# Earlier residual store after the attention projection, and a reordered layer-norm start in the lookup feed-forward (all engines)

A Trainium2 kernel in raw Bass, reviewed for correctness before it was run.

## The reference

~~~python
import numpy as np
import jax
import jax.numpy as jnp
def _softmax(x, axis=-1):
    return jax.nn.softmax(x, axis=axis)
def _gelu(x):
    return jax.nn.gelu(x, approximate=True)
def _silu(x):
    return jax.nn.silu(x)
def _sigmoid(x):
    return jax.nn.sigmoid(x)
def _layernorm(x, axis=-1, eps=1e-05):
    m = jnp.mean(x, axis=axis, keepdims=True)
    v = jnp.var(x, axis=axis, keepdims=True)
    return (x - m) / jnp.sqrt(v + eps)
def _scatter_add(tgt, idx, src, axis=0):
    return tgt.at[idx].add(src)
def _segment_sum(src, seg, n):
    return jax.ops.segment_sum(src, seg, n)
kernel_name = 'mk_seq_preln_d2_jaxref_r4_2d83eb'
def setup_inputs(seed: int=0):
    np.random.seed(seed)
    _w = jnp.asarray
    def _L0_attn_setup():
        import jax, jax.numpy as jnp
        import numpy as np
        D_MODEL = 512
        N_HEADS = 16
        HEAD_DIM = D_MODEL // N_HEADS
        B, T = (2, 512)
        key = jax.random.key(seed)
        ks = jax.random.split(key, 9)
        s = 0.02
        x = jax.random.normal(ks[0], (B, T, D_MODEL), dtype=jnp.float32)
        Wq = jax.random.normal(ks[1], (N_HEADS, D_MODEL, HEAD_DIM), dtype=jnp.float32) * s
        bq = jax.random.normal(ks[2], (N_HEADS, HEAD_DIM), dtype=jnp.float32) * s
        Wk = jax.random.normal(ks[3], (N_HEADS, D_MODEL, HEAD_DIM), dtype=jnp.float32) * s
        bk = jax.random.normal(ks[4], (N_HEADS, HEAD_DIM), dtype=jnp.float32) * s
        Wv = jax.random.normal(ks[5], (N_HEADS, D_MODEL, HEAD_DIM), dtype=jnp.float32) * s
        bv = jax.random.normal(ks[6], (N_HEADS, HEAD_DIM), dtype=jnp.float32) * s
        Wo = jax.random.normal(ks[7], (D_MODEL, D_MODEL), dtype=jnp.float32) * s
        bo = jax.random.normal(ks[8], (D_MODEL,), dtype=jnp.float32) * s
        return {'x': x, 'Wq': Wq, 'bq': bq, 'Wk': Wk, 'bk': bk, 'Wv': Wv, 'bv': bv, 'Wo': Wo, 'bo': bo}
    _L0_attn_in = _L0_attn_setup()
    def _L0_ffn_setup():
        import jax, jax.numpy as jnp
        import numpy as np
        TOP_K = 8
        def _masked_routing(router_logits):
            T, E = router_logits.shape
            sel_w, sel_e = jax.lax.top_k(router_logits, TOP_K)
            sel_w = jax.nn.softmax(sel_w.astype(jnp.float32), axis=1)
            rows = jnp.arange(T)[:, None]
            masked = jnp.zeros((T, E), dtype=jnp.float32).at[rows, sel_e].set(sel_w)
            count = jnp.zeros((E,), dtype=jnp.int32).at[sel_e.reshape(-1)].add(1)
            return (masked, count)
        key = jax.random.key(seed)
        k1, k2, k3, k4, k5 = jax.random.split(key, 5)
        B, S, H, E, I = (1, 512, 512, 32, 192)
        return {'hidden_states': jax.random.normal(k1, (B, S, H), dtype=jnp.float32), 'gate_w': jax.random.normal(k2, (E, H), dtype=jnp.float32) * H ** (-0.5), 'w_gate_proj': jax.random.normal(k3, (E, I, H), dtype=jnp.float32) * H ** (-0.5), 'w_up_proj': jax.random.normal(k4, (E, I, H), dtype=jnp.float32) * H ** (-0.5), 'w_down_proj': jax.random.normal(k5, (E, H, I), dtype=jnp.float32) * I ** (-0.5)}
    _L0_ffn_in = _L0_ffn_setup()
    def _L1_attn_setup():
        import jax, jax.numpy as jnp
        import numpy as np
        D_MODEL = 512
        D_STATE = 64
        D_HEAD = 64
        EXPAND = 2
        CHUNK = 64
        D_INNER = EXPAND * D_MODEL
        N_HEADS = D_INNER // D_HEAD
        PARAM_DIM = 1 + 2 * D_STATE
        def _ssd(a, Bm, Cm, X, Q):
            nb, l = a.shape
            ds = Bm.shape[-1]
            dh = X.shape[-1]
            nc = l // Q
            la = jnp.log(a).reshape(nb, nc, Q)
            cs = jnp.cumsum(la, axis=-1)
            Bc = Bm.reshape(nb, nc, Q, ds)
            Cc = Cm.reshape(nb, nc, Q, ds)
            Xc = X.reshape(nb, nc, Q, dh)
            tri = jnp.tril(jnp.ones((Q, Q), bool))
            L = jnp.where(tri, jnp.exp(cs[..., :, None] - cs[..., None, :]), 0.0)
            scores = jnp.einsum('znid,znjd->znij', Cc, Bc) * L
            y_diag = jnp.einsum('znij,znjh->znih', scores, Xc)
            decay_states = jnp.exp(cs[..., -1:] - cs)
            states = jnp.einsum('znj,znjd,znjh->zndh', decay_states, Bc, Xc)
            A_chunk = jnp.exp(cs[..., -1])
            def step(S, inp):
                Ac, st = inp
                S_prev = S
                return (Ac[:, None, None] * S + st, S_prev)
            S0 = jnp.zeros((nb, ds, dh), a.dtype)
            _, S_prev = jax.lax.scan(step, S0, (A_chunk.T, jnp.moveaxis(states, 1, 0)))
            S_prev = jnp.moveaxis(S_prev, 0, 1)
            y_inter = jnp.einsum('znid,zndh,zni->znih', Cc, S_prev, jnp.exp(cs))
            return (y_diag + y_inter).reshape(nb, l, dh)
        key = jax.random.key(seed)
        k0, k1, k2, k3 = jax.random.split(key, 4)
        x = jax.random.normal(k0, (1, 1024, D_MODEL), jnp.float32)
        w_in = jax.random.normal(k1, (2 * D_INNER, D_MODEL), jnp.float32) * 0.02
        w_param = jax.random.normal(k2, (N_HEADS * PARAM_DIM, D_MODEL), jnp.float32) * 0.02
        w_out = jax.random.normal(k3, (D_MODEL, D_INNER), jnp.float32) * 0.02
        return {'x': x, 'w_in': w_in, 'w_param': w_param, 'w_out': w_out}
    _L1_attn_in = _L1_attn_setup()
    def _L1_ffn_setup():
        import jax, jax.numpy as jnp
        import numpy as np
        HIDDEN = 512
        INTER = 1376
        LUT_SIZE = 16
        def _ghost_linear(x, idx, lut):
            w = lut[idx]
            return jnp.einsum('bsh,oh->bso', x, w)
        key = jax.random.key(seed)
        k_x, k_lut, k_g, k_u, k_d = jax.random.split(key, 5)
        x = jax.random.normal(k_x, (2, 1024, HIDDEN), dtype=jnp.float32)
        lut = jax.random.normal(k_lut, (LUT_SIZE,), dtype=jnp.float32) * 0.02
        gate_idx = jax.random.randint(k_g, (INTER, HIDDEN), 0, LUT_SIZE, dtype=jnp.int32)
        up_idx = jax.random.randint(k_u, (INTER, HIDDEN), 0, LUT_SIZE, dtype=jnp.int32)
        down_idx = jax.random.randint(k_d, (HIDDEN, INTER), 0, LUT_SIZE, dtype=jnp.int32)
        return {'x': x, 'lut': lut, 'gate_idx': gate_idx, 'up_idx': up_idx, 'down_idx': down_idx}
    _L1_ffn_in = _L1_ffn_setup()
    _d = {'L0_attn_x': _L0_attn_in['x'], 'L0_attn_Wq': _L0_attn_in['Wq'], 'L0_attn_bq': _L0_attn_in['bq'], 'L0_attn_Wk': _L0_attn_in['Wk'], 'L0_attn_bk': _L0_attn_in['bk'], 'L0_attn_Wv': _L0_attn_in['Wv'], 'L0_attn_bv': _L0_attn_in['bv'], 'L0_attn_Wo': _L0_attn_in['Wo'], 'L0_attn_bo': _L0_attn_in['bo'], 'L0_ffn_gate_w': _L0_ffn_in['gate_w'], 'L0_ffn_w_gate_proj': _L0_ffn_in['w_gate_proj'], 'L0_ffn_w_up_proj': _L0_ffn_in['w_up_proj'], 'L0_ffn_w_down_proj': _L0_ffn_in['w_down_proj'], 'L1_attn_w_in': _L1_attn_in['w_in'], 'L1_attn_w_param': _L1_attn_in['w_param'], 'L1_attn_w_out': _L1_attn_in['w_out'], 'L1_ffn_lut': _L1_ffn_in['lut'], 'L1_ffn_gate_idx': _L1_ffn_in['gate_idx'], 'L1_ffn_up_idx': _L1_ffn_in['up_idx'], 'L1_ffn_down_idx': _L1_ffn_in['down_idx']}
    _x0 = _d['L0_attn_x']
    _d['L0_attn_x'] = jax.random.normal(jax.random.fold_in(jax.random.key(seed), 1), (2, 1024, 512), dtype=_x0.dtype)
    del _x0
    return _d
def reference(L0_attn_x, L0_attn_Wq, L0_attn_bq, L0_attn_Wk, L0_attn_bk, L0_attn_Wv, L0_attn_bv, L0_attn_Wo, L0_attn_bo, L0_ffn_gate_w, L0_ffn_w_gate_proj, L0_ffn_w_up_proj, L0_ffn_w_down_proj, L1_attn_w_in, L1_attn_w_param, L1_attn_w_out, L1_ffn_lut, L1_ffn_gate_idx, L1_ffn_up_idx, L1_ffn_down_idx):
    def _L0_attn_ref(x, Wq, bq, Wk, bk, Wv, bv, Wo, bo):
        import jax, jax.numpy as jnp
        import numpy as np
        D_MODEL = 512
        N_HEADS = 16
        HEAD_DIM = D_MODEL // N_HEADS
        B, T = (2, 512)
        Bn, Tn, C = x.shape
        H, _, D = Wq.shape
        scale = D ** (-0.5)
        q = jnp.einsum('btc,hcd->bhtd', x, Wq) + bq[None, :, None, :]
        k = jnp.einsum('btc,hcd->bhtd', x, Wk) + bk[None, :, None, :]
        v = jnp.einsum('btc,hcd->bhtd', x, Wv) + bv[None, :, None, :]
        scores = jnp.einsum('bhtd,bhsd->bhts', q, k) * scale
        neg = jnp.finfo(scores.dtype).min
        causal = jnp.triu(jnp.full((Tn, Tn), neg, dtype=scores.dtype), k=1)
        probs = jax.nn.softmax(scores + causal, axis=-1)
        y = jnp.einsum('bhts,bhsd->bhtd', probs, v)
        y = y.transpose(0, 2, 1, 3).reshape(Bn, Tn, H * D)
        return y @ Wo + bo
    def _L0_ffn_ref(hidden_states, gate_w, w_gate_proj, w_up_proj, w_down_proj):
        import jax, jax.numpy as jnp
        import numpy as np
        TOP_K = 8
        def _masked_routing(router_logits):
            T, E = router_logits.shape
            sel_w, sel_e = jax.lax.top_k(router_logits, TOP_K)
            sel_w = jax.nn.softmax(sel_w.astype(jnp.float32), axis=1)
            rows = jnp.arange(T)[:, None]
            masked = jnp.zeros((T, E), dtype=jnp.float32).at[rows, sel_e].set(sel_w)
            count = jnp.zeros((E,), dtype=jnp.int32).at[sel_e.reshape(-1)].add(1)
            return (masked, count)
        B, S, H = hidden_states.shape
        x = hidden_states.reshape(-1, H)
        router_logits = x @ gate_w.T
        masked_w, _count = _masked_routing(router_logits)
        g = jnp.einsum('th,eih->tei', x, w_gate_proj)
        u = jnp.einsum('th,eih->tei', x, w_up_proj)
        h = jax.nn.silu(g) * u
        h = h * masked_w[:, :, None]
        out = jnp.einsum('tei,ehi->th', h, w_down_proj)
        return out.reshape(B, S, H)
    def _L1_attn_ref(x, w_in, w_param, w_out):
        import jax, jax.numpy as jnp
        import numpy as np
        D_MODEL = 512
        D_STATE = 64
        D_HEAD = 64
        EXPAND = 2
        CHUNK = 64
        D_INNER = EXPAND * D_MODEL
        N_HEADS = D_INNER // D_HEAD
        PARAM_DIM = 1 + 2 * D_STATE
        def _ssd(a, Bm, Cm, X, Q):
            nb, l = a.shape
            ds = Bm.shape[-1]
            dh = X.shape[-1]
            nc = l // Q
            la = jnp.log(a).reshape(nb, nc, Q)
            cs = jnp.cumsum(la, axis=-1)
            Bc = Bm.reshape(nb, nc, Q, ds)
            Cc = Cm.reshape(nb, nc, Q, ds)
            Xc = X.reshape(nb, nc, Q, dh)
            tri = jnp.tril(jnp.ones((Q, Q), bool))
            L = jnp.where(tri, jnp.exp(cs[..., :, None] - cs[..., None, :]), 0.0)
            scores = jnp.einsum('znid,znjd->znij', Cc, Bc) * L
            y_diag = jnp.einsum('znij,znjh->znih', scores, Xc)
            decay_states = jnp.exp(cs[..., -1:] - cs)
            states = jnp.einsum('znj,znjd,znjh->zndh', decay_states, Bc, Xc)
            A_chunk = jnp.exp(cs[..., -1])
            def step(S, inp):
                Ac, st = inp
                S_prev = S
                return (Ac[:, None, None] * S + st, S_prev)
            S0 = jnp.zeros((nb, ds, dh), a.dtype)
            _, S_prev = jax.lax.scan(step, S0, (A_chunk.T, jnp.moveaxis(states, 1, 0)))
            S_prev = jnp.moveaxis(S_prev, 0, 1)
            y_inter = jnp.einsum('znid,zndh,zni->znih', Cc, S_prev, jnp.exp(cs))
            return (y_diag + y_inter).reshape(nb, l, dh)
        b, l, _ = x.shape
        xr = x @ w_in.T
        inp, res = (xr[..., :D_INNER], xr[..., D_INNER:])
        params = (x @ w_param.T).reshape(b, l, N_HEADS, PARAM_DIM)
        dt = jax.nn.softplus(params[..., 0])
        a = jnp.exp(-dt)
        Bp = params[..., 1:1 + D_STATE]
        Cp = params[..., 1 + D_STATE:]
        nb = b * N_HEADS
        y = _ssd(a.reshape(nb, l), Bp.reshape(nb, l, D_STATE), Cp.reshape(nb, l, D_STATE), inp.reshape(nb, l, D_HEAD), CHUNK)
        y = y.reshape(b, l, D_INNER)
        out = y * jax.nn.silu(res)
        return out @ w_out.T
    def _L1_ffn_ref(x, lut, gate_idx, up_idx, down_idx):
        import jax, jax.numpy as jnp
        import numpy as np
        HIDDEN = 512
        INTER = 1376
        LUT_SIZE = 16
        def _ghost_linear(x, idx, lut):
            w = lut[idx]
            return jnp.einsum('bsh,oh->bso', x, w)
        gate = _ghost_linear(x, gate_idx, lut)
        up = _ghost_linear(x, up_idx, lut)
        h = jax.nn.silu(gate) * up
        return _ghost_linear(h, down_idx, lut)
    x = L0_attn_x
    x = x + _L0_attn_ref(_layernorm(x, axis=-1), L0_attn_Wq, L0_attn_bq, L0_attn_Wk, L0_attn_bk, L0_attn_Wv, L0_attn_bv, L0_attn_Wo, L0_attn_bo)
    x = x + _L0_ffn_ref(_layernorm(x, axis=-1), L0_ffn_gate_w, L0_ffn_w_gate_proj, L0_ffn_w_up_proj, L0_ffn_w_down_proj)
    x = x + _L1_attn_ref(_layernorm(x, axis=-1), L1_attn_w_in, L1_attn_w_param, L1_attn_w_out)
    x = x + _L1_ffn_ref(_layernorm(x, axis=-1), L1_ffn_lut, L1_ffn_gate_idx, L1_ffn_up_idx, L1_ffn_down_idx)
    return x
_drawn_inputs = setup_inputs
def setup_inputs(seed=0):
    import zlib
    import numpy as np
    out = dict(_drawn_inputs(seed))
    spreads = {}
    factors = {'L0_attn_Wq': 7.226,
     'L0_attn_bq': 8.0,
     'L0_attn_Wk': 7.872,
     'L0_attn_bk': 8.0,
     'L0_attn_bv': 3.985}
    for name, (base, spread) in spreads.items():
        noise = np.random.default_rng([zlib.crc32(name.encode()), seed]).standard_normal(out[name].shape)
        drawn = base * np.exp(spread * noise) if base else spread * noise
        out[name] = jnp.asarray(drawn.astype(out[name].dtype))
    for name, factor in factors.items():
        out[name] = (out[name] * factor).astype(out[name].dtype)
    return out
~~~

## The kernel before

This version passed the check below.

Parts that the change does not touch are left out, as marked.

~~~python
import math
import concourse.bass as bass
from concourse import mybir
from collections import namedtuple
from contextlib import ExitStack
F32 = mybir.dt.float32
I32 = mybir.dt.int32
ALU = mybir.AluOpType
ACT = mybir.ActivationFunctionType
AX = mybir.AxisListType
P = 128
N_TOK = 2048
D = 512
KD = D // P
TILES = N_TOK // P
GROUP = 512
GROUPS = N_TOK // GROUP
LN_EPS = 1e-5
INTER = 1376
JT = -(-INTER // P)
LUT = 16
F32R = mybir.dt.float32r
BF16 = mybir.dt.bfloat16
F16 = mybir.dt.float16
HEADS = 16
DH = D // HEADS
BATCH = 2
T = N_TOK // BATCH
TB = T // P
SCALE = DH ** -0.5
NEG = -1.0e30
def semaphores(ctx, nc):
# ... lines 33 to 38 left out
    def sem(name):
        taken.append(nc.alloc_semaphore(name))
        return taken[-1]
    return sem
QUARTERS = 4
# ... lines 44 to 46 left out
def load_tokens(nc, x_in, x_res, ident):
    x_loaded = [nc.alloc_semaphore(f"x_loaded{q}") for q in range(QUARTERS)]
    with ExitStack() as ctx:
        ident_zeroed = ctx.enter_context(nc.semaphore("ident_zeroed"))
# ... lines 51 to 61 left out
EARLY = KD - 1
EARLY_HEADS = EARLY * (P // DH)
EARLY_ROWS = EARLY_HEADS * (P // HEADS)
SUM_W = N_TOK // (P // HEADS)
CHUNKS_A_GROUP = GROUP // SUM_W
# ... lines 67 to 81 left out
def attention(nc, block, sem, x_in, x_res, x_loaded, ident, w, b_qk, b_v, wo, bo, w_raw, w_split):
    qk = {n: nc.dram_tensor(f"{n}_parts", (HEADS, 2, DH, 2 * BATCH + 1, GROUP), F32).ap()[:, :, :, :2 * BATCH, :].rearrange("h a d (s b) t -> h a d s b t", s=2) for n in "qk"}
    with ExitStack() as ctx:
        v_rows = ctx.enter_context(nc.sbuf_tensor("v_rows", [P, TILES, D], F32))
        yT = nc.dram_tensor("yT", (HEADS, DH, N_TOK), F32).ap()
        all_sums = nc.dram_tensor("prob_sums", (HEADS, N_TOK), F32).ap()
        HALF, HB = T // 2, TB // 2
        sems = norm_and_project(nc, block, sem, x_in, x_res, x_loaded, ident, w, b_qk, b_v, bo, qk, v_rows)
        sb = lambda n, s, dt=F32: ctx.enter_context(nc.sbuf_tensor(n, s, dt))
# ... lines 91 to 117 left out
def norm_and_project(nc, block, sem, x_in, x_res, x_loaded, ident, w, b_qk, b_v, bo, qk, v_rows):
    MT = 2 * D // P
    HT = P // DH
    PS = 4
    BUFS = 3
    XB = 2
    SUB = GROUP // P
    PAIR = 2
    PAIRS_OF_TILES = TILES // PAIR
    STAGES = 4
    STEPS = [(g, m) for g in range(GROUPS - 1) for m in range(MT)] + [(GROUPS - 1, half * MT // 2 + m) for m in range(MT // 2) for half in range(2)]
    V_EVERY = len(STEPS) // TILES
    PIECES = [(c, k) for c in (0, 2, 1) for k in range(KD)]
    FIRST_HEADS = (GROUPS - 1) * MT + 5
    UNITS = [unit for n in range(MT) for unit in ([("qk", n)] if n % V_EVERY < V_EVERY - 1 else [("qk", n), ("v", n // V_EVERY)])]
    assert len(UNITS) == TILES - SUB and BATCH * T == N_TOK
    with ExitStack() as ctx:
        sb = lambda n, s, dt=F32: ctx.enter_context(nc.sbuf_tensor(n, s, dt))
# ... lines 136 to 142 left out
        ps_x = [ctx.enter_context(nc.psum_tensor(f"a_ps_x{b}", [P, KD, P], F32)) for b in range(2)]
        ps = [ctx.enter_context(nc.psum_tensor(f"qk_ps{i}", [P, GROUP], F32)) for i in range(PS)]
        ps_v = [ctx.enter_context(nc.psum_tensor(f"v_ps{i}", [P, D], F32)) for i in range(2)]
# ... lines 146 to 240 left out
        def _(act):
            def deviations(p):
                act.wait_ge(var_done, p + 1)
                nc.scalar.activation(std[:, pair(p)], var_eps[:, pair(p)], ACT.Sqrt).then_inc(std_done, 1)
# ... lines 245 to 257 left out
            for p in range(2):
                deviations(p)
            for i in range(SUB):
                high_w(i)
                high_x(i)
                if i == 1:
                    deviations(2)
            for n in range(KD, 2 * KD):
                high_w(n)
            act.wait_ge(bias_loaded, 32)
            for u, (kind, n) in enumerate(UNITS):
# ... lines 269 to 271 left out
                if u % PAIR == 1 and u // PAIR + 3 < PAIRS_OF_TILES:
                    deviations(u // PAIR + 3)
                if 1 <= u <= KD:
                    high_w(2 * KD + u - 1)
# ... lines 276 to 278 left out
        def _(dve):
            def pair_moments(p):
# ... lines 281 to 288 left out
                nc.vector.tensor_scalar_add(var_eps[:, pair(p)], mv[:, pair(p), 1], LN_EPS).then_inc(var_done, 1)
            def normalize(i):
                p = i // PAIR
                if i % PAIR == 0:
# ... lines 293 to 313 left out
            for i in range(SUB + 1):
                normalize(i)
                if i > 0:
                    low_x(i - 1)
# ... lines 318 to 320 left out
            for u, (kind, n) in enumerate(UNITS):
# ... lines 322 to 324 left out
                if i + 1 < TILES:
                    normalize(i + 1)
                if kind == "qk":
                    low_qk(n)
# ... lines 329 to 345 left out
def attend(nc, block, sem, projected, own, qk, v_rows, yT, all_sums, w_raw, w_split, raw, parts_of, wo, wo_hi, wo_lo, wo_split, q_st, k_st,
           v_pair, probs, y_st, raw_wo, neg_max, both_max, max_cols, ident, ident_r, ident_bf, mask, mask_T, marks, warm):
    E = 2
    BODIES = HEADS // E
    HALF = T // 2
    HB = TB // 2
    CHUNKS = [(s, max(s * P, t0), t0 + HALF - max(s * P, t0)) for t0 in range(0, T, HALF) for s in range((t0 + HALF) // P)]
    LOWER = [(a, tb, 0, (tb + 1) * P) for a in range(BATCH) for tb in reversed(range(HB))]
    UPPER = [(a, tb, c, min(HALF, (tb + 1) * P - c)) for c in range(0, T, HALF) for a in range(BATCH) for tb in reversed(range(HB, TB))]
    ROWS = LOWER + UPPER
    NCH = len(CHUNKS)
    N_LOW = len(LOWER)
    N_Q_UP = N_LOW + BATCH * HB
    PER_UNIT = BATCH * NCH
    RING = 4
    Q_BUFS = 3
    BUFS = 3
    VW = DH + 1
    COL = 64
    K_QK = 3 * DH
    GU, DN = W_GU, W_RAW - W_GU
    ONES, FROM_POOL, CONSTS = E, 8, 4
    assert E == 2 and len(ROWS) == PER_UNIT and NCH == 12 and N_LOW == 8 and EXPERTS == 2 * HEADS
    with ExitStack() as ctx:
        (raw_gu, raw_dn), (gu_parts, dn_parts) = raw, parts_of
        pb = lambda n, w: ctx.enter_context(nc.psum_tensor(n, [P, w], F32))
# ... lines 372 to 796 left out
def project_and_route(nc, block, sem, attended, x_res, ident, x_hi, x_lo, xn, gate_wT, gw, x_rows, weight, chosen, zeros, acc, acc_ready, pads_ready):
    SUB = GROUP // P
    STEPS = [(g, k) for g in range(GROUPS) for k in range(KD)]
    ORDER = [0, 2, 1, 3]
    HT = P // DH
    Y_BUFS, BUFS, OUTS = len(attended.y), EARLY, 5
    LAST = GROUPS - 1
# ... lines 804 to 809 left out
    with ExitStack() as ctx:
        sb = lambda n, s: ctx.enter_context(nc.sbuf_tensor("m_ln_" + n, s, F32))
        stats, mv, stage = sb("stats", [P, TILES, 6]), sb("mv", [P, TILES, 2]), sb("stage", [P, KD, EXPERTS])
        var_eps, std, rstd, shift = [sb(n, [P, TILES]) for n in ("var_eps", "std", "rstd", "shift")]
        ps_n = [ctx.enter_context(nc.psum_tensor(f"o_ps_n{b}", [P, GROUP], F32)) for b in range(BUFS)]
        ps_o = [ctx.enter_context(nc.psum_tensor(f"o_ps_o{b}", [P, D], F32)) for b in range(OUTS)]
        ps_x = [t[:, :].rearrange("p (k t) -> p k t", k=KD) for t in ps_n]
        TAKEN, TERMS = -3.0e38, 2
# ... lines 818 to 822 left out
        routed, copied, turned, taken, top_found, shift_found, rest_found, zeroed, joined = [
            sem("r_" + n) for n in ("routed", "copied", "turned", "taken", "top_found", "shift_found", "rest_found", "zeroed", "terms_joined")]
        step_done, product, added = [sem("o_" + n) for n in ("step_done", "product", "added")]
        stats_done, aggregated, var_done, std_done, rstd_done, shift_ready, xn_ready, transposed, x_hi_done, x_lo_done, rows_stored = [
            sem("m_ln_" + n) for n in ("stats_done", "aggregated", "var_done", "std_done", "rstd_done", "shift_ready", "xn_ready", "transposed",
                                       "hi_done", "lo_done", "rows_stored")]
        gw_loaded, gw_hi_done, gw_lo_done = sem("gw_loaded"), sem("gw_hi_done"), sem("gw_lo_done")
        of_group = lambda g: slice(g * SUB, (g + 1) * SUB)
        toks = lambda i: slice(i * P, (i + 1) * P)
        @block.sync
        def _(sp):
            sp.dma_start(attended.sums_b[late_rows, :], all_sums[EARLY_HEADS:, :].rearrange("h (a t) -> (h a) t", t=SUM_W)).then_inc(sums_loaded[2], 16)
            for n, (q, k) in list(enumerate(STEPS))[Y_BUFS:]:
                g = ORDER[q]
                sp.wait_ge(y_ready, n - Y_BUFS + 1)
                heads = yT[k * HT:(k + 1) * HT, :, g * GROUP:(g + 1) * GROUP].rearrange("h d t -> (h d) t")
                sp.dma_start(y[n % Y_BUFS], heads).then_inc(loaded[n % Y_BUFS], 16)
                if n == Y_BUFS:
                    sp.dma_start(stage[:, :, :], gate_wT.rearrange("(k p) e -> p k e", p=P)).then_inc(gw_loaded, 16)
            for i in range(TILES):
                sp.wait_ge(xn_ready, i + 1)
                sp.dma_start(x_rows[toks(of_tile(i)), :D], xn[:, i, :]).then_inc(rows_stored, 16)
            sp.wait_ge(zeroed, 1)
            sp.dma_start(x_rows[N_TOK:, :], zeros[:, :ROW_W]).then_inc(pads_ready, 16)
            sp.dma_start(acc[0][:N_TOK, :].rearrange("(n p) d -> p n d", p=P), x_res[:, :, :]).then_inc(acc_ready, 16)
            sp.dma_start(acc[0][N_TOK:, :], zeros[:, :D]).then_inc(acc_ready, 16)
            for a in range(D // P):
                sp.dma_start(acc[1].rearrange("(p n) d -> p (n d)", p=P)[:, a * PADDED:(a + 1) * PADDED], zeros[:, :]).then_inc(acc_ready, 16)
        @block.gpsimd
        def _(pool):
            pool.wait_ge(transposed, TILES)
            pool.wait_ge(rows_stored, 16 * TILES)
            pool.memset(zeros[:, :], 0.0).then_inc(zeroed, 1)
        @block.tensor
        def _(pe):
            def spread_inverse(n):
                g, k = STEPS[n]
                if n >= BUFS:
                    pe.wait_ge(lo_done, n - BUFS + 1)
                rows = early_rows if k < EARLY else late_rows
                if k == 0:
                    pe.wait_ge(chunk_taken, (2 * g + 1) * 2 * CHUNKS_A_GROUP)
# ... lines 865 to 869 left out
            def project_tile(n, s):
                g, k = STEPS[n]
                i = g * SUB + s
                if k == 0 and i >= OUTS:
                    pe.wait_ge(added, i - OUTS + 1)
                for m, (yt, w) in enumerate([(y_hi, wo_hi), (y_lo, wo_hi), (y_hi, wo_lo)]):
                    last = nc.tensor.matmul(ps_o[i % OUTS][:, :], yt[n % BUFS][:, s * P:(s + 1) * P], w[:, k, :], start=(k == 0 and m == 0), stop=(k == KD - 1 and m == 2))
# ... lines 877 to 887 left out
            def scores(q):
                group = slice(ORDER[q] * GROUP, (ORDER[q] + 1) * GROUP)
                pe.wait_ge(x_lo_done, (q + 1) * SUB)
                if q == 0:
                    pe.wait_ge(gw_lo_done, 1)
                    pe.wait_ge(added, TILES)
                nc.tensor.matmul(ps_T[q][:TERMS * EXPERTS, :], gw[:, 0, :], x_hi[:, 0, group], start=True, stop=False)
                for k in range(KD):
# ... lines 896 to 928 left out
        def _(act):
            def take_chunks(q, rows):
# ... lines 931 to 933 left out
                mark_chunks(nc, inverse, rows, ORDER[q], attended.in_chunk, of_chunk[q % 2], chunk_taken)
            def deviations(g):
                act.wait_ge(var_done, g + 1)
                nc.scalar.activation(std[:, of_group(g)], var_eps[:, of_group(g)], ACT.Sqrt).then_inc(std_done, 1)
            def normalize(i):
                act.wait_ge(shift_ready, i // SUB + 1)
                nc.scalar.activation(xn[:, i, :], x_res[:, of_tile(i), :], ACT.Identity, bias=shift[:, i:i + 1], scale=rstd[:, i:i + 1]).then_inc(xn_ready, 1)
# ... lines 941 to 951 left out
            for n, (group, at) in list(enumerate(STEPS))[EARLY:]:
# ... lines 953 to 967 left out
                if at == 0 and group >= 2:
                    deviations(group - 2)
                if at >= 2 and group >= 2:
                    for i in range(2):
                        normalize((group - 2) * SUB + (at - 2) * 2 + i)
            deviations(LAST - 1)
            for i in range(TILES):
                act.wait_ge(transposed, i + 1)
                nc.scalar.copy(x_hi[:, :, toks(of_tile(i))], ps_x[i % BUFS]).then_inc(x_hi_done, 1)
                if i < SUB:
                    normalize((LAST - 1) * SUB + i)
                if i == SUB:
                    deviations(LAST)
                if SUB < i <= 2 * SUB:
                    normalize(LAST * SUB + i - SUB - 1)
                if i in (2 * SUB, 3 * SUB):
                    take_scores(i // SUB - 2)
# ... lines 985 to 995 left out
        def _(dve):
# ... lines 997 to 1003 left out
            def add(g):
                for s in range(SUB):
                    i = g * SUB + s
                    dve.wait_ge(product, i + 1)
                    nc.vector.tensor_tensor(x_res[:, of_tile(i), :], ps_o[i % OUTS][:, :], x_res[:, of_tile(i), :], ALU.add).then_inc(added, 1)
            def tile_stats(i):
                dve.wait_ge(added, i + 1)
                nc.vector.bn_stats(stats[:, i, :], x_res[:, of_tile(i), :]).then_inc(stats_done, 1)
            def moments(g):
                dve.wait_ge(stats_done, (g + 1) * SUB)
                for i in range(g * SUB, (g + 1) * SUB):
                    nc.vector.bn_aggr(mv[:, i, :], stats[:, i, :]).then_inc(aggregated, 1)
                dve.wait_ge(aggregated, (g + 1) * SUB)
                nc.vector.tensor_scalar_add(var_eps[:, of_group(g)], mv[:, of_group(g), 1], LN_EPS).then_inc(var_done, 1)
            def scales(g):
                dve.wait_ge(std_done, g + 1)
                nc.vector.reciprocal(rstd[:, of_group(g)], std[:, of_group(g)]).then_inc(rstd_done, 1)
# ... lines 1021 to 1036 left out
            for n, (g, k) in list(enumerate(STEPS))[EARLY:]:
# ... lines 1038 to 1043 left out
                if k == 0 and g >= 2:
                    moments(g - 2)
                if k == 1 and g > 0:
                    add(g - 1)
                if k == 1 and g >= 2:
                    scales(g - 2)
                if k >= 2 and g > 0:
                    for i in range(2):
# ... lines 1052 to 1055 left out
            low_part(len(STEPS) - 1)
            moments(LAST - 1)
            add(LAST)
            scales(LAST - 1)
            for i in range(TILES):
                low_x(i)
                if i < SUB:
                    tile_stats(LAST * SUB + i)
                if i == SUB - 1:
                    moments(LAST)
                if i == SUB + 1:
                    scales(LAST)
                if i == SUB + 2:
                    nc.vector.tensor_reduce(join[:, :], ident[:, :].rearrange("p (b e) -> p e b", e=EXPERTS), AX.X, ALU.add).then_inc(joined, 1)
# ... lines 1070 to 1074 left out
EXPERTS = 32
TOP_K = 8
INTER_E = 192
REST_E = INTER_E - P
W_GU = KD * 2 * INTER_E
REST_W = D
W_RAW = W_GU + D + REST_W
HALF_W = W_GU + D
W_EXPERT = 2 * HALF_W + REST_W
PAD = 2
GU_ROW, DN_ROW = 2 * INTER_E + PAD, D + PAD
GU_ROWS, DN_ROWS = 2 * KD, 3
SLOT = GU_ROWS * GU_ROW + DN_ROWS * DN_ROW
SLOTS = P
BLOCKS = 160
PER_EXPERT = N_TOK // SLOTS
ROW_W = D + EXPERTS
RING = 6
LOOKUP = 516
LOOKUPS = 3 * INTER * D // P // LOOKUP
EARLY_LOOKUPS = 10
PADDED = N_TOK + P
BLOCK_COLS = 2
assert BLOCKS >= N_TOK * TOP_K // SLOTS + EXPERTS - 1 and BLOCKS <= BLOCK_COLS * P
U, X_TURNS = 16, 16
# ... lines 1100 to 1109 left out
def load_expert(nc, sp, j, block_meta, w_split, ring, gate_up_loaded, down_loaded, free=None):
    NB = BLOCK_COLS * P
    EXPERT_AT, RING_AT, NEW_AT = 0, NB, 2 * NB
    W_UP, DN_AT = 2 * INTER_E, GU_ROWS * GU_ROW
# ... lines 1114 to 1124 left out
def mixture_of_experts(nc, attention_block, block, sem, attended, x_res, ident, gate_wT, w_split, lut, idx, w_ffn, shared_block):
    x_rows = nc.dram_tensor("x_rows", (PADDED, ROW_W), F32).ap()
    acc = [nc.dram_tensor(f"expert_sum{b}", (PADDED, D), F32).ap() for b in range(2)]
    meta = nc.dram_tensor("block_meta", (3, BLOCK_COLS * P), I32).ap()
    acc_ready, pads_ready = [nc.alloc_semaphore(n) for n in ("acc_ready", "x_pads_ready")]
    with ExitStack() as ctx:
        sb = lambda n, s, dt=F32: ctx.enter_context(nc.sbuf_tensor(n, s, dt))
# ... lines 1132 to 1135 left out
        gu_loaded, dn_loaded = [[nc.alloc_semaphore(f"m_{n}_loaded{b}") for b in range(U)] for n in ("gate_up", "down")]
        with ExitStack() as first:
            sb_f = lambda n, s: first.enter_context(nc.sbuf_tensor(n, s, F32R))
            x_hi, x_lo = sb_f("m_x_hi", [P, KD, N_TOK]), sb_f("m_x_lo", [P, KD, N_TOK])
            gw = sb_f("gate_w_parts", [P, KD, 2 * EXPERTS])
            xn = xg[:, :TILES * D].rearrange("p (n d) -> p n d", n=TILES)
            project_and_route(nc, block, sem, attended, x_res, ident, x_hi, x_lo, xn, gate_wT, gw, x_rows, weight, chosen, zeros, acc, acc_ready, pads_ready)
            attention_block.close()
        ring = sb("m_ring", [P, RING * SLOT], F32R)
        dispatch(nc, weight, chosen, x_rows, meta, block_meta, token_of, pads_ready, shared, ring, w_split, gu_loaded, dn_loaded)
        sums_ready = experts(nc, x_res, ident, x_rows, acc, block_meta, token_of, w_split, acc_ready, lut, idx, w_ffn, xg, ring, gu_loaded, dn_loaded, shared_block)
    return acc, sums_ready
def dispatch(nc, weight, chosen, x_rows, meta, block_meta, token_of, pads_ready, shared, ring, w_split, gu_loaded, dn_loaded):
    E, C, RT, B = EXPERTS, BLOCK_COLS, 8, 4
    PAIR = 2
    PAIRS = TOP_K // PAIR
    assert N_TOK <= 2048 and max(BLOCKS, SLOTS) <= 2048
    with ExitStack() as ctx:
        sb = lambda n, s, dt=F32: ctx.enter_context(nc.sbuf_tensor("d_" + n, s, dt))
# ... lines 1155 to 1170 left out
        ps_rank, ps_count, ps_token = [ctx.enter_context(nc.psum_tensor("d_ps_" + n, s, F32)) for n, s in (("rank", [P, TILES, E]), ("count", [P, E]), ("token", [P, BLOCKS]))]
# ... lines 1172 to 1180 left out
        CONSTANTS = 9
# ... lines 1182 to 1322 left out
def experts(nc, x_res, ident, x_rows, acc, block_meta, token_of, w_split, acc_ready, lut, idx, w_ffn, xg_all, ring, gu_loaded, dn_loaded, shared_block):
    TURNS = 8
    BODIES = BLOCKS // U
    NB = BLOCK_COLS * P
    EXPERT_AT, RING_AT = 0, NB
    GU_HI, GU_LO, DN_AT = 0, KD * GU_ROW, GU_ROWS * GU_ROW
    DN_HI, DN_LO, DN_REST = [DN_AT + n * DN_ROW for n in range(DN_ROWS)]
    W_UP = 2 * INTER_E
    STEPS = 19
    assert BLOCKS % U == 0 and BODIES == EARLY_LOOKUPS and LUT == 16
    with ExitStack() as ctx:
        sb = lambda n, s, dt=F32: ctx.enter_context(nc.sbuf_tensor("m_" + n, s, dt))
# ... lines 1335 to 1343 left out
        pb = lambda n, s: [ctx.enter_context(nc.psum_tensor(f"m_ps_{n}{b}", s, F32)) for b in range(2)]
        ps_x, ps_u, ps_h, ps_y = pb("x", [P, KD, P]), pb("u", [P, 512]), pb("h", [P, 2, 2 * P]), pb("y", [P, D])
        sem = lambda n: nc.alloc_semaphore("m_" + n)
# ... lines 1347 to 1367 left out
        def _(pool):
            LAG = 12
# ... lines 1370 to 1375 left out
            def scatter(j):
                pool.wait_ge(y_done, j + 1)
                if j >= 2:
                    pool.wait_ge(scattered[(j - 2) % TURNS], (j - 2) // TURNS * 16 + 16)
                pool.indirect_dma_start(acc[j % 2], rows_at(j), y[j % TURNS], None,
                                        bounds_check=PADDED - 1, oob_is_err=True, compute_op=ALU.add).then_inc(scattered[j % TURNS], 16)
            pool.wait_ge(acc_ready, 16 * (2 + D // P))
            for j in range(BLOCKS + LAG):
                if j < BLOCKS:
# ... lines 1385 to 1449 left out
        def _(act):
# ... lines 1451 to 1491 left out
            load_idx(0)
            act.wait_ge(acc_ready, 16 * (2 + D // P))
            split_x(0, 0)
            for b in range(U):
# ... lines 1496 to 1582 left out
STATE = 64
DHEAD = 64
S_HEADS = 16
D_INNER = S_HEADS * DHEAD
M_TILES = S_HEADS + S_HEADS // 2 + D_INNER // P
CHUNK_TOK = P // S_HEADS
CHUNKS = N_TOK // CHUNK_TOK
SEQ_TOK = N_TOK // 2 // S_HEADS
STEPS = SEQ_TOK // CHUNK_TOK
SEQS = 4
S_TOK = SEQS * SEQ_TOK
S_GROUPS = N_TOK // S_TOK
GATE_TILE = S_HEADS + S_HEADS // 2
HALVES = 2
HALF_TOK = S_TOK // HALVES
rows_of = lambda half: slice(half * STATE, (half + 1) * STATE)
STATE_WORDS = 2 * CHUNKS + CHUNKS // 2 + P + TILES * D + S_HEADS * HALF_TOK
Scanned = namedtuple("Scanned", "block gated_done all_gated o_done all_out o_added added_until project_last add_last")
def state_space(nc, x_res, ident, expert_sums, w_proj, w_dt, w_out, lut, idx, w_ffn, sums_ready, shared_block, last_block):
    proj = nc.dram_tensor("proj", (M_TILES, P, N_TOK), F32).ap()
    z_dram = nc.dram_tensor("z_dt", (S_HEADS, N_TOK), F32).ap()
    cs_dram = nc.dram_tensor("log_decay", (CHUNKS, P), F32).ap()
    with ExitStack() as ctx:
        sb = lambda n, s: ctx.enter_context(nc.sbuf_tensor(n, s, F32))
# ... lines 1607 to 1612 left out
        bx_loaded, c_loaded, gate_loaded, cs_loaded = [[nc.alloc_semaphore(f"{n}_loaded{b}") for b in range(2)] for n in ("bx", "c", "gate", "cs")]
# ... lines 1614 to 1628 left out
def project(nc, x_res, expert_sums, second, w_dt, w_proj, proj, ident, z_dram, cs_dram, csT, decay, a_chunk, mask, lut, idx, w_ffn, first_loads, sums_ready, shared_block):
    H = CHUNKS // P
    SUB = GROUP // P
    XB = 4
    PAIR = 2
    PAIRS_OF_TILES = TILES // PAIR
    B_TILES = S_HEADS
    PAIRS_OF_LOOKUPS = (LOOKUPS - EARLY_LOOKUPS) // 2
    BEHIND = 2
    ADDED_BY_VECTOR = 2
    assert EARLY_LOOKUPS % 2 == 0 and PAIRS_OF_LOOKUPS + BEHIND <= M_TILES // 2
    with ExitStack() as ctx:
        sb = lambda n, s, dt=F32: ctx.enter_context(nc.sbuf_tensor(n, s, dt))
# ... lines 1642 to 1654 left out
        ps = [ctx.enter_context(nc.psum_tensor(f"s_ps{g}", [P, GROUP], F32)) for g in range(GROUPS)]
        shared = [ctx.enter_context(nc.psum_tensor(f"s_shared{b}", [P, 2 * 512], F32)) for b in range(2)]
# ... lines 1657 to 1843 left out
        def _(act):
            for b in range(2):
                act.sem_inc(stored[b], 16)
            def deviations(p):
                act.wait_ge(var_done, p + 1)
                nc.scalar.activation(std[:, pair(p)], var_eps[:, pair(p)], ACT.Sqrt).then_inc(std_done, 1)
# ... lines 1850 to 1852 left out
            def take_out(m, b, g, func):
                act.wait_ge(product, m * GROUPS + g + 1 + 2 * GROUPS)
                nc.scalar.activation(out[b][:, of_group(g)], ps[g][:, :], func).then_inc(out_done, 1)
            def normalize(i):
                act.wait_ge(shift_ready, i // PAIR + 1)
                if i >= XB:
# ... lines 1859 to 1861 left out
            nc.scalar.copy(dt_hi[:, :, :], dt_raw[:, :, :]).then_inc(dt_hi_done, 1)
            deviations(0)
            for i in range(PAIR):
                normalize(i)
            for i in range(TILES):
                act.wait_ge(transposed, i + 1)
                nc.scalar.copy(x_hi[:, :, toks(i)], ps_x[i % 2]).then_inc(x_hi_done, 1)
                if i % PAIR == 0 and i // PAIR + 1 < PAIRS_OF_TILES:
                    deviations(i // PAIR + 1)
                if i + PAIR < TILES:
                    normalize(i + PAIR)
                g, past = divmod(i, SUB)
                if g > 0 and past == 1:
# ... lines 1875 to 1896 left out
        def _(dve):
# ... lines 1898 to 1921 left out
            def low_part(i):
                dve.wait_ge(x_hi_done, i + 1)
                nc.vector.tensor_tensor(x_lo[:, :, toks(i)], ps_x[i % 2], x_hi[:, :, toks(i)].bitcast(F32), ALU.subtract).then_inc(x_lo_done, 1)
            def scales(p):
                dve.wait_ge(std_done, p + 1)
                nc.vector.reciprocal(rstd[:, pair(p)], std[:, pair(p)]).then_inc(rstd_done, 1)
# ... lines 1928 to 1931 left out
            for p in range(2):
# ... lines 1933 to 1935 left out
                if p == 0:
                    scales(0)
            for i in range(TILES):
                p = i // PAIR
                if i % PAIR == 0 and p + 1 < PAIRS_OF_TILES:
                    scales(p + 1)
                low_part(i)
                if p + 2 < PAIRS_OF_TILES:
# ... lines 1944 to 1977 left out
            LEVELS = LUT // 2 + 11
# ... lines 1979 to 2012 left out
def scan(nc, last_block, x_res, ident, proj, cs_dram, csT, decay, a_chunk, mask, w_out, bx0, cs0, c0, bx_loaded, c_loaded, gate_loaded, cs_loaded):
    N_POS = S_TOK * S_HEADS
    TT = S_TOK // P
    KO = D_INNER // P
    NC = SEQS * STEPS
    PER_HALF = SEQS // HALVES
    LINKS = STEPS - 1
    BODIES = S_GROUPS // 2
    with ExitStack() as ctx:
        sb = lambda n, s: ctx.enter_context(nc.sbuf_tensor(n, s, F32))
# ... lines 2023 to 2035 left out
        pb = lambda n, w=512: ctx.enter_context(nc.psum_tensor(n, [P, w], F32))
# ... lines 2037 to 2311 left out
def lut_feed_forward(nc, scanned, x_res, ident, w_ffn, out):
    RUNS = 2 * GROUPS
    SUB = GROUP // P
    BODIES = (JT - 1) // 2
    PARTS = 3
    LAST_ROWS = INTER - (JT - 1) * P
# ... lines 2318 to 2322 left out
    with ExitStack() as ctx:
        sb = lambda n, s, dt=F32: ctx.enter_context(nc.sbuf_tensor(n, s, dt))
# ... lines 2325 to 2330 left out
        w_hi, w_lo = [w_hi0, sb("f_w_hi1", [P] + w_parts, F32R)], [w_lo0, sb("f_w_lo1", [P] + w_parts, F32R)]
        raw = [sb(f"f_raw{b}", [P] + w_parts) for b in range(2)]
        silu, h = [sb(f"f_silu{b}", [P, GROUP]) for b in range(2)], [sb(f"f_h{b}", [P, GROUP]) for b in range(2)]
        h_hi, h_lo = [sb(f"f_h_hi{b}", [P, GROUP], F32R) for b in range(2)], [sb(f"f_h_lo{b}", [P, GROUP], F32R) for b in range(2)]
        x_hi, x_lo = sb("f_x_hi", [P, KD, N_TOK], F32R), sb("f_x_lo", [P, KD, N_TOK], F32R)
        by_k = lambda w: w.rearrange("p (k i) -> p k i", i=P)
        ps_o = [ctx.enter_context(nc.psum_tensor(f"f_ps_o{s}", [P, D], F32)) for s in range(SUB)]
        ps_g, ps_u = [[ctx.enter_context(nc.psum_tensor(f"f_ps_{c}{b}", [P, GROUP], F32)) for b in range(2)] for c in "gu"]
        sem = nc.alloc_semaphore
        loaded = [sem(f"f_loaded{b}") for b in range(2)]
        stored = sem("out_stored")
        w_hi_done, w_lo_done, up_done, silu_done, h_done, hi_done, lo_done, down_done, added = [
            sem("f_" + n) for n in ("w_hi_done", "w_lo_done", "up_done", "silu_done", "h_done", "hi_done", "lo_done", "down_done", "added")]
        stats_done, aggregated, var_done, std_done, rstd_done, xn_ready, transposed, x_hi_done, x_lo_done, first_loaded, first_hi_done, first_lo_done = [
            sem("f_ln_" + n) for n in ("stats_done", "aggregated", "var_done", "std_done", "rstd_done", "xn_ready", "transposed", "hi_done", "lo_done",
                                       "first_loaded", "first_hi_done", "first_lo_done")]
        block = scanned.block
        AHEAD, TURNED_BEHIND = 3, 2
        tiles_of = lambda g: range(g * SUB, (g + 1) * SUB)
        turned = [t[:, :].rearrange("p (k t) -> p k t", k=KD) for t in ps_o]
        toks_of = lambda i: slice(i * P, (i + 1) * P)
        group_of = lambda q: slice(q * SUB, (q + 1) * SUB)
        runs_of = lambda final: GROUPS if final else RUNS
        rows_of = lambda it: LAST_ROWS if isinstance(it, int) and it == BODIES else P
        @block.sync
        def _(sp):
            def load(j, b, rows):
                sp.wait_ge(w_lo_done, j + 1)
                for part, w in ((0, gate), (1, up)):
                    dst = raw[b][:, part, :].rearrange("p (k i) -> p k i", i=P)[:, :, :rows]
                    sp.dma_start(dst, w[:, :, bass.ds(j * P, rows)]).then_inc(loaded[b], 16)
                sp.dma_start(raw[b][:rows, 2, :], down[bass.ds(j * P, rows), :]).then_inc(loaded[b], 16)
            sp.wait_ge(scanned.gated_done, scanned.all_gated)
            for part, w in ((0, gate), (1, up)):
                sp.dma_start(by_k(first[:, part, :]), w[:, :, :P]).then_inc(first_loaded, 16)
# ... lines 2366 to 2373 left out
            for i in range(TILES):
                sp.wait_ge(added, SUB + BODIES * RUNS * SUB + i + 1)
                sp.dma_start(out_rows[:, i, :], x_res[:, i, :]).then_inc(stored, 16)
            sp.wait_ge(stored, 16 * TILES)
# ... lines 2378 to 2383 left out
        def _(pe):
# ... lines 2385 to 2392 left out
            def first_up(r):
                pe.wait_ge(x_lo_done, (r + 1) * SUB)
                pe.wait_ge(h_done, r + 1)
                for ps, part in ((ps_g, 0), (ps_u, 1)):
# ... lines 2397 to 2404 left out
                    if part == 0:
                        for i in tiles_of(r + 1):
                            turn(i)
                last.then_inc(up_done, 1)
            def up_product(it, r):
                n, b, g, r2, rows = it * RUNS + r, r // GROUPS % 2, r % GROUPS, r % 2, rows_of(it)
                if g == 0:
                    pe.wait_ge(w_lo_done, it * 2 + r // GROUPS + 3)
                if isinstance(n, int) and n == AHEAD:
                    pe.wait_ge(x_lo_done, TILES)
                pe.wait_ge(h_done, n + 1)
# ... lines 2416 to 2421 left out
            def down_product(it, r):
# ... lines 2423 to 2427 left out
                for s in range(SUB):
                    pe.wait_ge(added, n * SUB + s + 1)
                    toks = slice(s * P, (s + 1) * P)
                    terms = [(h_hi[r2], w_hi[b]), (h_lo[r2], w_hi[b]), (h_hi[r2], w_lo[b])]
# ... lines 2432 to 2444 left out
            for part, project in enumerate(scanned.project_last):
                if part == TURNED_BEHIND:
                    for i in tiles_of(0):
                        turn(i)
                project(pe)
            for r in range(AHEAD):
                first_up(r)
            body(0, False, AHEAD)
            with pe.Fori(1, BODIES - 1) as it:
                body(it, False)
# ... lines 2455 to 2461 left out
        def _(act):
# ... lines 2463 to 2476 left out
            def body(it, final):
                for r in range(runs_of(final)):
                    silu_of(it, r)
                    high_h(it, r)
                    if r % GROUPS < PARTS and not final:
                        split_next(split_hi, it, r)
            def deviations(q):
                act.wait_ge(var_done, q + 1)
                nc.scalar.activation(std[:, group_of(q)], var_eps[:, group_of(q)], ACT.Sqrt).then_inc(std_done, 1)
            def high_x(i):
                act.wait_ge(transposed, i + 1)
                nc.scalar.copy(x_hi[:, :, toks_of(i)], turned[i % SUB][:, :, :]).then_inc(x_hi_done, 1)
            act.sem_inc(w_hi_done, PARTS)
            deviations(0)
            act.wait_ge(first_loaded, 16 * PARTS)
            for part in range(PARTS):
                nc.scalar.copy(w_hi[0][:, part, :], first[:, part, :]).then_inc(first_hi_done, 1)
            for i in tiles_of(0):
                high_x(i)
            for r in range(AHEAD):
                deviations(r + 1)
                for i in tiles_of(r + 1):
                    high_x(i)
                silu_of(0, r)
                if r < 2:
                    high_h(0, r)
            for r in range(RUNS):
                if r >= AHEAD:
                    silu_of(0, r)
                if r >= 2:
                    high_h(0, r)
                if r % GROUPS < PARTS:
                    split_next(split_hi, 0, r)
            with act.Fori(1, BODIES - 1) as it:
                body(it, False)
            body(BODIES - 1, False)
            body(BODIES, True)
        @block.vector
        def _(dve):
            dve.sem_inc(h_done, 2)
            dve.sem_inc(added, SUB)
            dve.sem_inc(w_lo_done, 3)
            def split_lo(j, loads, b, part, rows):
# ... lines 2520 to 2523 left out
            def add_run(it, r):
                n = it * RUNS + r
                dve.wait_ge(down_done, n + 3)
                for s in range(SUB):
                    i = (r % GROUPS) * SUB + s
                    nc.vector.tensor_tensor(x_res[:, i, :], ps_o[s][:, :], x_res[:, i, :], ALU.add).then_inc(added, 1)
            def hidden(it, r):
                rows = rows_of(it)
# ... lines 2532 to 2537 left out
            def body(it, final):
# ... lines 2539 to 2546 left out
                add_run(it, runs - 1)
            def moments(q):
                for i in tiles_of(q):
                    nc.vector.bn_stats(stats[:, i, :], x_res[:, i, :]).then_inc(stats_done, 1)
                dve.wait_ge(stats_done, (q + 1) * SUB)
                for i in tiles_of(q):
                    nc.vector.bn_aggr(mv[:, i, :], stats[:, i, :]).then_inc(aggregated, 1)
                dve.wait_ge(aggregated, (q + 1) * SUB)
                nc.vector.tensor_scalar_add(var_eps[:, group_of(q)], mv[:, group_of(q), 1], LN_EPS).then_inc(var_done, 1)
            def scales(q):
                dve.wait_ge(std_done, q + 1)
                nc.vector.reciprocal(rstd[:, group_of(q)], std[:, group_of(q)]).then_inc(rstd_done, 1)
                dve.wait_ge(rstd_done, q + 1)
            def normalize(i):
                if i >= SUB:
                    dve.wait_ge(transposed, i - SUB + 1)
                nc.vector.tensor_scalar(xn[:, i % SUB, :], x_res[:, i, :], mv[:, i, 0:1], rstd[:, i:i + 1], ALU.subtract, ALU.mult).then_inc(xn_ready, 1)
            def low_x(i):
                dve.wait_ge(x_hi_done, i + 1)
                nc.vector.tensor_tensor(x_lo[:, :, toks_of(i)], turned[i % SUB][:, :, :], x_hi[:, :, toks_of(i)].bitcast(F32), ALU.subtract).then_inc(x_lo_done, 1)
            moments(0)
            scales(0)
            for i in tiles_of(0):
                normalize(i)
            moments(1)
            scanned.add_last[0](dve)
            for i in tiles_of(0):
                low_x(i)
            scales(1)
            for i in tiles_of(1):
                normalize(i)
            scanned.add_last[1](dve)
            for r in range(AHEAD):
                if r > 0:
                    scales(r + 1)
                    for i in tiles_of(r + 1):
                        normalize(i)
                if r + 2 < GROUPS:
                    moments(r + 2)
                for i in tiles_of(r + 1):
                    low_x(i)
                hidden(0, r)
                if r < 2:
                    low_h(0, r)
            for r in range(RUNS):
                if r > 0:
                    add_run(0, r - 1)
                if r >= AHEAD:
                    hidden(0, r)
                if r >= 2:
                    low_h(0, r)
                if r % GROUPS < PARTS:
                    split_next(split_lo, 0, r)
            add_run(0, RUNS - 1)
            with dve.Fori(1, BODIES - 1) as it:
                body(it, False)
            body(BODIES - 1, False)
            body(BODIES, True)
def build_program(nc, t, out):
    with ExitStack() as ctx:
        x_res = ctx.enter_context(nc.sbuf_tensor("x_res", [P, TILES, D], F32))
        ident = ctx.enter_context(nc.sbuf_tensor("ident", [P, P], F32))
        w_ffn = nc.dram_tensor("w_ffn", (LOOKUPS, P, LOOKUP), F32).ap()
        x_loaded = load_tokens(nc, t["x"], x_res, ident)
        w_split = nc.dram_tensor("w_split", (EXPERTS, P, W_EXPERT), F32).ap()
# ... lines 2612 to 2655 left out
def kernel(**inputs):
# ... lines 2657 to 2660 left out
    t = {n: nc.dram_tensor(n, a.shape, mybir.dt.from_np(a.dtype), kind="ExternalInput").ap() for n, a in arrays.items()}
    out = nc.dram_tensor("out", (N_TOK, D), F32, kind="ExternalOutput").ap()
# ... lines 2663 to 2666 left out
~~~

## The change

The change shortens two hand-overs. After the attention projection, the residual copy into `acc[0]` no longer queues behind the memset of `zeros`; it goes out once every tile of `x_res` has been added. In the last feed-forward, layer-norm statistics for group 2 are taken between the last adds of the scan, and those for group 3 right after the last one. Scales and normalisation for the next group then run ahead of `hidden`, so the PE finds its transposes' inputs ready, and the first transposes sit one projection part later.

~~~diff
--- before.py
+++ after.py
@@ -841,11 +841,12 @@
                     sp.dma_start(stage[:, :, :], gate_wT.rearrange("(k p) e -> p k e", p=P)).then_inc(gw_loaded, 16)
             for i in range(TILES):
                 sp.wait_ge(xn_ready, i + 1)
                 sp.dma_start(x_rows[toks(of_tile(i)), :D], xn[:, i, :]).then_inc(rows_stored, 16)
+            sp.wait_ge(added, TILES)
+            sp.dma_start(acc[0][:N_TOK, :].rearrange("(n p) d -> p n d", p=P), x_res[:, :, :]).then_inc(acc_ready, 16)
             sp.wait_ge(zeroed, 1)
             sp.dma_start(x_rows[N_TOK:, :], zeros[:, :ROW_W]).then_inc(pads_ready, 16)
-            sp.dma_start(acc[0][:N_TOK, :].rearrange("(n p) d -> p n d", p=P), x_res[:, :, :]).then_inc(acc_ready, 16)
             sp.dma_start(acc[0][N_TOK:, :], zeros[:, :D]).then_inc(acc_ready, 16)
             for a in range(D // P):
                 sp.dma_start(acc[1].rearrange("(p n) d -> p (n d)", p=P)[:, a * PADDED:(a + 1) * PADDED], zeros[:, :]).then_inc(acc_ready, 16)
         @block.gpsimd
@@ -2344,9 +2345,9 @@
         stats_done, aggregated, var_done, std_done, rstd_done, xn_ready, transposed, x_hi_done, x_lo_done, first_loaded, first_hi_done, first_lo_done = [
             sem("f_ln_" + n) for n in ("stats_done", "aggregated", "var_done", "std_done", "rstd_done", "xn_ready", "transposed", "hi_done", "lo_done",
                                        "first_loaded", "first_hi_done", "first_lo_done")]
         block = scanned.block
-        AHEAD, TURNED_BEHIND = 3, 2
+        AHEAD, TURNED_BEHIND = 3, 3
         tiles_of = lambda g: range(g * SUB, (g + 1) * SUB)
         turned = [t[:, :].rearrange("p (k t) -> p k t", k=KD) for t in ps_o]
         toks_of = lambda i: slice(i * P, (i + 1) * P)
         group_of = lambda q: slice(q * SUB, (q + 1) * SUB)
@@ -2492,12 +2493,14 @@
             for part in range(PARTS):
                 nc.scalar.copy(w_hi[0][:, part, :], first[:, part, :]).then_inc(first_hi_done, 1)
             for i in tiles_of(0):
                 high_x(i)
+            deviations(1)
             for r in range(AHEAD):
-                deviations(r + 1)
                 for i in tiles_of(r + 1):
                     high_x(i)
+                if r + 2 < GROUPS:
+                    deviations(r + 2)
                 silu_of(0, r)
                 if r < 2:
                     high_h(0, r)
             for r in range(RUNS):
@@ -2569,23 +2572,23 @@
             for i in tiles_of(0):
                 normalize(i)
             moments(1)
             scanned.add_last[0](dve)
+            moments(2)
             for i in tiles_of(0):
                 low_x(i)
             scales(1)
             for i in tiles_of(1):
                 normalize(i)
             scanned.add_last[1](dve)
+            moments(3)
             for r in range(AHEAD):
-                if r > 0:
-                    scales(r + 1)
-                    for i in tiles_of(r + 1):
-                        normalize(i)
-                if r + 2 < GROUPS:
-                    moments(r + 2)
                 for i in tiles_of(r + 1):
                     low_x(i)
+                if r + 2 < GROUPS:
+                    scales(r + 2)
+                    for i in tiles_of(r + 2):
+                        normalize(i)
                 hidden(0, r)
                 if r < 2:
                     low_h(0, r)
             for r in range(RUNS):
~~~

## The check

The check is the build for the chip, then a run in the instruction-level simulator with its race detector on. The run must end, and the outputs must be finite and agree with the reference within bounds. The ways it can end:

A. it passes
B. a data race: two accesses to the same memory (SBUF, PSUM or DRAM) that nothing orders, a PSUM bank conflict among them
C. a semaphore race: a wait that different increments can meet, or an increment or clear that is not ordered with a wait and can change what the wait sees
D. deadlock or hang: instructions wait on each other for ever, whether the build finds the cycle, the simulator stops, or the run times out
E. NaN or inf turns up in an output or on the way
F. wrong values: finite, but they differ from the reference by more than the check allows
G. a read of memory that was never written or still holds another tile's data, or an access out of bounds
H. the build refuses the kernel: no space, an operand or instruction that the hardware rules do not allow, or a check of the builder such as low-precision accumulation
I. the chip stops the program with an error

## The review, before the run

**Residual store.** The DMA reads `x_res`, which the vector engine writes in `add`, each instruction with `.then_inc(added, 1)`. There are TILES = 16 of them, and SP now has `sp.wait_ge(added, TILES)`. The earlier `xn_ready` waits already imply it. The source does not depend on `zeros`, so leaving the `zeroed` wait behind is safe. `acc_ready` still receives 2 + D // P = 6 DMAs, 96 in all. Both visible consumers wait for the full `16 * (2 + D // P)`, so completion order does not matter. `pads_ready` keeps its single DMA. Safe.

**Scalar order in the feed-forward.** `deviations(1)` keeps its place after `high_x(0..3)`. `deviations(2)` and `deviations(3)` follow `high_x` of groups 1 and 2. They need `var_done` 3 and 4, which `moments(2)` and `moments(3)` now supply before the vector loop. Safe.

**Deadlock, trip by trip.**
- r = 0: `low_x(4..7)` needs `x_hi_done` 5..8, hence `turn(4..7)` in `first_up(0)`. That needs `x_lo_done` 4 and `xn_ready` 8, both earlier in vector order. `scales(2)` needs `deviations(2)`, which follows `high_x(7)`. `normalize(8..11)` needs `transposed` 5..8, already met.
- r = 1 repeats this with groups 2 and 3. `first_up(1)` waits `h_done` 2, which is preloaded.
- r = 2 has only `low_x(12..15)`. `first_up(2)` waits `h_done` 3, which `hidden(0, 0)` supplies.

No cycle appears.

**`xn` and PSUM reuse.** `xn[:, i % SUB]` is rewritten only after `transposed` reaches i - 3. The `ps_o` banks are turned again only after `first_up(r)` has waited `x_lo_done` for (r + 1) * SUB. Within a tile, `low_x` waits for `x_hi_done`, so ACT and DVE do not share a bank at once.

**`TURNED_BEHIND = 3`.** `turn(0..3)` runs only if `part == TURNED_BEHIND` occurs, so `project_last` must have at least four entries. The old value proves only three. Two tiles in two pieces, or two groups of two tiles, would give four, but the list is not shown. With three entries the transposes would vanish and `low_x(0)` would hang. The banks are not a new worry. In the old order part 2 ran right after these transposes, so its bank must already be disjoint from theirs.

**Least trusted: `scanned.add_last[1](dve)` followed at once by `moments(3)`.** The last adds write the final tiles of `x_res` on the vector engine; tile 15 is surely among them. `moments(3)` opens with `nc.vector.bn_stats(stats[:, i, :], x_res[:, i, :])` for i = 12..15, with no wait before any of the four reads. Its first wait, on `stats_done` 16, comes after them.

In the old order `moments(2)` stood between the two. It read tiles 8..11, and its waits on `stats_done` 12 and `aggregated` 12 followed the last add in the same in-order queue. They therefore also proved that add complete before group 3 was read. Hoisting `moments(3)` removes that cover.

The Trainium skill's page "VectorE: DVE Perf Modes" says the drain between vector instructions does not make a same-engine read after write safe, and that a semaphore is needed. The kernel follows that elsewhere: `tile_stats` waits `added` on the engine that incremented it, and `scales` waits `rstd_done`. Here a trailing wait on `o_added` inside `add_last[1]` would close the gap, but no shown line has one.

`moments(2)` after `add_last[0]` looks harmless, because tiles 8..11 should have been added earlier in the scan.

**Numerics and memory.** Arithmetic, shapes and dtypes are unchanged. `stats`, `mv`, `var_eps` and `rstd` use disjoint columns per group. If the read is unordered, the race detector would speak before any value differs.

Chances: A 0.38, B 0.49, C 0.01, D 0.07, E 0.01, F 0.02, G 0.01, H 0.01, I 0.00.

Forecast: B

## The result

The version failed with a data race.

~~~text
RaceCondition: Single-core race (core 0)
READ(x_res) without proper synchronization with prior op WRITE(x_res) which is DVE instruction #3067, but this READ is only synchronized with DVE instructions through #3062.
Prior Instruction I-27137 : DVE TensorTensor wait:S[o_done]>=20 out=[dt.float32@x_res_set+7680:[[8192, 128], [1, 512]]] in=[dt.float32@s_ps_o1_set:[[512, 128], [1, 512]], dt.float32@x_res_set+7680:[[8192, 128], [1, 512]]] op=AluOpType.add  update:S[o_added_s]++1
Current Instruction I-27141 : DVE BNStats out=[dt.float32@f_ln_stats_set+90:[[96, 128], [1, 6]]] in=[dt.float32@x_res_set+7680:[[8192, 128], [1, 512]]]  update:S[f_ln_stats_done]++1
~~~

## The repair

A later version passed the same check. Against the failing version:

~~~diff
--- before.py
+++ after.py
@@ -2574,19 +2574,20 @@
             moments(1)
             scanned.add_last[0](dve)
             moments(2)
             for i in tiles_of(0):
                 low_x(i)
             scales(1)
             for i in tiles_of(1):
                 normalize(i)
             scanned.add_last[1](dve)
-            moments(3)
+            dve.wait_ge(scanned.o_added, scanned.added_until + 2)
+            moments(GROUPS - 1)
             for r in range(AHEAD):
                 for i in tiles_of(r + 1):
                     low_x(i)
                 if r + 2 < GROUPS:
                     scales(r + 2)
                     for i in tiles_of(r + 2):
                         normalize(i)
                 hidden(0, r)
                 if r < 2:
~~~

## Why

**The fault.** The change places `moments(3)` directly after `scanned.add_last[1](dve)`. The body of `moments` begins with `nc.vector.bn_stats(stats[:, i, :], x_res[:, i, :])` for the four tiles of its group. Its first wait, `dve.wait_ge(stats_done, (q + 1) * SUB)`, comes only after those four reads. Nothing shown between the last residual add and the read of that tile waits for the add to finish.

**The message.** Both operands start at `x_res_set+7680`, and 7680 / 512 = 15, so the tile is 15. The output `f_ln_stats_set+90` agrees, since 90 / 6 = 15. `moments(3)` covers tiles 12 to 15, so the reported read is its fourth `bn_stats`. Instructions I-27137 and I-27141 are four apart, which fits the add followed by the `bn_stats` of tiles 12, 13, 14 and 15.

The detector reports ordering only through DVE instruction #3062, while the add is #3067. The code fits this if separate waits are not counted:
- `scales(1)` issues one `reciprocal` and then waits `rstd_done`, which would be #3062.
- `normalize(4)` to `normalize(7)` would be #3063 to #3066. Their waits are on `transposed`, for older tiles.
- The add would be #3067, the only add issued by `add_last[1]`.

On this reading the last of its own instructions that the vector engine had waited for was the reciprocal, five instructions before the add. The detector raised nothing on tiles 12 to 14, so their adds were already ordered. Only tile 15 was open.

**Why the old order passed.** After `add_last[1]` came `moments(2)` at r = 0, with waits for `stats_done` 12 and `aggregated` 12. At r = 1 `scales(2)` waited for `rstd_done` 3, and only then did `moments(3)` run. Each of those waits needs a vector instruction issued after the add. By the detector's account, which speaks of order "through" an instruction, that covers the add as well. These waits were written for other values. Moving `moments(2)` and `moments(3)` up took them out of the gap.

**The repair.** The line that cures it is `dve.wait_ge(scanned.o_added, scanned.added_until + 2)`, between the last add and the reads. The failing add carries `update:S[o_added_s]++1`, which appears to be that semaphore, so the engine waits for the completion of the add itself. The `+ 2` fits one add in each of the two `add_last` parts. This is real ordering between writer and reader and does not merely silence the check.

`moments(GROUPS - 1)` is the same call as `moments(3)`, because GROUPS = 2048 / 512 = 4. It has no part in the cure.

The repair leaves the rest of the change alone: the earlier store to `acc[0]`, the new order on the scalar engine, `moments(2)` after `add_last[0]` and `TURNED_BEHIND = 3`. The repaired version passes with all of them, so none was a fault under this check. In particular, the part that issues `turn(0)` to `turn(3)` must exist.

**Not settled.** The bodies of `add_last` are left out, so the number of adds in each is inferred from instruction numbers and from `+ 2`. The failing run stopped at the race, so it does not show whether the values would have differed.

## On a chip

Harm is possible but doubtful, and was not run. The Trainium skill's page "VectorE: DVE Perf Modes" says a same-engine read after write is not made safe by the drain and reports stale reads between consecutive vector instructions, but it also says that one intervening vector instruction removed the staleness in its measurements. Here the code puts three `bn_stats` between the add and the read of tile 15, so this rests on that page and on the code's order.

## The review in hindsight

The review was right, in letter and in place. The deciding step compared what stood between the last add and `moments(3)` before and after the move. It noted that the waits in the old `moments(2)` "therefore also proved that add complete before group 3 was read", and that "Hoisting `moments(3)` removes that cover." It did not take the shared in-order queue for ordering, and it saw that the first wait in `moments` comes after the reads.

It also named a thing that would close the gap, a trailing wait on `o_added` inside `add_last[1]`. The repair puts a wait on that semaphore just after the call.

Its worry over `TURNED_BEHIND = 3` was kept as a condition on a list that is left out, and the repaired run settles it as safe. It called `moments(2)` after `add_last[0]` harmless, and the runs agree.

## What to carry to other kernels

When work is hoisted next to the producer of its input on the same engine, list every wait that used to lie between the two and ask which one also proved the producer finished. A wait written for another value may have been the only cover. Queue order on the vector engine does not order a read after a write, either for the race detector or by the Trainium skill's page "VectorE: DVE Perf Modes". Put a wait on the producer's own semaphore before the first read; a wait placed after the reads comes too late.
